# A change to a kernel

A Trainium2 kernel in raw Bass. Each change is traced through the code before it is run; then its result is given, and at the end why.

## The inputs

From the reference program:

~~~python
kernel_name = 'mk_xattn_seq_d1_seqx_r4_c4c494'
~~~

The reference program's inputs, by name, type and shape:

~~~text
x: float32 [32, 128, 512]
ctx_2048: float32 [32, 128, 512]
L0_xattn_ln1_w: float32 [512]
L0_xattn_ln1_b: float32 [512]
L0_xattn_ln2_w: float32 [512]
L0_xattn_ln2_b: float32 [512]
L0_xattn_maa_x: float32 [512]
L0_xattn_maa_w1: float32 [512, 160]
L0_xattn_maa_w2: float32 [5, 32, 512]
L0_xattn_maa_stack: float32 [5, 512]
L0_xattn_time_decay: float32 [512]
L0_xattn_decay_w1: float32 [512, 64]
L0_xattn_decay_w2: float32 [64, 512]
L0_xattn_faaaa: float32 [32, 16]
L0_xattn_Wr: float32 [512, 512]
L0_xattn_Wk: float32 [512, 512]
L0_xattn_Wv: float32 [512, 512]
L0_xattn_Wg: float32 [512, 512]
L0_xattn_Wo: float32 [512, 512]
L0_xattn_gn_w: float32 [512]
L0_xattn_gn_b: float32 [512]
L0_xattn_ffn_maa_k: float32 [512]
L0_xattn_ffn_maa_r: float32 [512]
L0_xattn_ffn_Wk: float32 [512, 512]
L0_xattn_ffn_Wr: float32 [512, 512]
L0_xattn_ffn_Wv: float32 [512, 512]
~~~

## The kernel

This version passes the check below. Parts that the changes do not touch are left out, as marked.

~~~python
from contextlib import ExitStack
import concourse.bass as bass
from concourse import mybir
F32 = mybir.dt.float32
ALU = mybir.AluOpType
ACT = mybir.ActivationFunctionType
AX = mybir.AxisListType
P = 128
E = 512
G = E // P
S = 16
HG = P // S
L = 128
L1 = L + 1
BATCH = 32
NB = 2
TB = NB * L
NBLK = BATCH // NB
MAA = 32
DEC = 64
EPS = 1e-5
UNITS = NB * G
R64B, R16C, R4C, R64A, RST = 0, 64, 160, 256, 320
RMW = R64A - R16C
REC4, END4 = 28, (0, 4, 16, 28)
REC16, END16 = 112, (0, 16, 64, 112)
NK, NR, NBON = 25, 6, 3
LN1W, LN1B, LN2W, LN2B, MAAX, MK, MW, MV, MR, MG, TD, FAAAA, GNW, GNB, FMK, FMR = range(16)
MIXES = {"mixW": (MW, 1, 0, 0), "mixK": (MK, 0, 1, 1), "mixG": (MG, 2, 0, 2),
         "mixR": (MR, 3, 1, 3), "mixV": (MV, 2, 0, 4)}
WR, WK, WV, WG, WO, FWK, FWR, FWV = range(8)
DENSE = {"k": (WK, 1, 1), "g": (WG, 0, 2), "r": (WR, 1, 3), "v": (WV, 0, 4)}
TASKS = ["mixW", "wv", "z", "mixK", "c02_1", "mixG", "decay", "k", "yT", "g", "c1v_1", "mixR",
         "wo", "mixV", "r", "x2T", "v", "xT", "c02_0", "kk", "c1v_0", "rr", "h"]
AHEAD = {name: 1 for name in TASKS} | {
# ... lines 36 to 42 left out
PE_ORDER = ["mixW", "kt0", "V7", "kv0", "wv.0", "aT1", "A0", "wv.1", "z", "V0", "mixK", "c02_1", "A1", "mixG",
# ... lines 44 to 46 left out
ACT_ORDER = ["kt0", "dec0", "att1", "E0", "gn_square", "z", "gn_std", "E1", "decay", "E2", "k", "yT", "g", "vtm1",
             "E3", "kt1", "dec1", "E4", "r", "x2T", "E5", "v", "xT", "E6", "att0", "kk", "vtm0", "rr", "h", "E7"]
DVE_ORDER = ["mixW", "kv0", "attb1", "chain1", "gn_sum", "wv", "gn_var", "mixK", "c02_1", "gn_rec", "mixG",
             "chain1b", "ln1_stats", "ln1", "g", "c1v_1", "mixR", "attb0", "wo", "ln2_stats", "kv1", "mixV",
             "ln2", "chain0", "x2T", "c02_0", "xT", "c1v_0", "chain0b"]
POOL_ORDER = ["mixW", "gn_sub", "rch1", "wv", "mixK", "gn_scale", "mixG", "c02_1", "rch1b", "ln1_stats",
              "yT", "bon1", "mixR", "ln2_stats", "mixV", "rch0", "c02_0", "bon0", "rch0b"]
SP_ORDER = ["x", "M1", "S0", "F1", "M2", "out", "x2", "M3", "M4", "M5", "S1", "F0", "M6", "M7", "M0"]
class Block:
    def __init__(self, reg, mul, off):
        self.reg, self.mul, self.off = reg, mul, off
    def plus(self, n):
        return Block(self.reg, self.mul, self.off + n)
    def index(self):
        return self.off if self.reg is None else self.reg * self.mul + self.off
    def count(self, per, more):
        c = self.off * per + more
        return c if self.reg is None else self.reg * (self.mul * per) + c
    def past(self, per, more):
        return self.reg is not None or self.off * per + more > 0
def build(nc, A):
    ctx = ExitStack()
    with ctx:
        def sb(name, shape, dt=F32):
            return ctx.enter_context(nc.sbuf_tensor(name, shape, dt))
        def sem(name):
            return ctx.enter_context(nc.semaphore(name))
        wts = sb("wts", [P, 8, G, E])
# ... lines 75 to 79 left out
        dec1 = sb("dec1", [P, G, DEC])
        vecs = sb("vecs", [P, 16, G])
        ident = sb("ident", [P, P])
        headall = sb("headall", [P, P])
        consts = sb("consts", [P, 8])
        half, epsc, carry, one = consts[:, 0:2], consts[:, 2:4], consts[:, 4:5], consts[:, 5:6]
        xu = sb("xu", [P, G * TB])
        xt = xu[:, :].rearrange("p (b e) -> p b e", b=NB)
        ut = xu[:, :].rearrange("p (g t) -> p g t", g=G)
        prev1 = sb("prev1", [P, G, NB])
        bst = sb("bst", [P, NB, 6])
        mv1 = sb("mv1", [P, NB, 2])
        rstd1 = sb("rstd1", [P, NB])
        xnT = sb("xnT", [P, G, NB, L1])
        sx = sb("sx", [P, G, TB])
# ... lines 95 to 97 left out
        x5 = [sb(f"x5{p}", [P, G, TB]) for p in range(2)]
# ... lines 99 to 103 left out
        gT = [sb(f"gT{p}", [P, G, TB]) for p in range(2)]
# ... lines 105 to 126 left out
        kk = cen[:, :, :].rearrange("p b e -> p (b e)")
        yT = sb("yT", [P, G, TB])
        sq = yT[:, :, :].rearrange("p g t -> p (g t)")
        prev0 = sb("prev0", [P, G, NB])
        x2 = sb("x2", [P, NB, E])
        bst2 = sb("bst2", [P, NB, 6])
        mv2 = sb("mv2", [P, NB, 2])
        rstd2 = sb("rstd2", [P, NB])
        sx2 = sb("sx2", [P, G, TB])
        yo = sx2[:, :, :].rearrange("p g t -> p (g t)")
        pair = [ctx.enter_context(nc.psum_tensor(f"pair{p}", [P, 2, 512], F32)) for p in range(2)]
        at_ps = ctx.enter_context(nc.psum_tensor("at_ps", [P, 512], F32))
        att_ps = ctx.enter_context(nc.psum_tensor("att_ps", [P, 2, NB, G, 64], F32))
        kv_ps = ctx.enter_context(nc.psum_tensor("kv_ps", [P, E], F32))
        (sel_in, lora_in, setup, x_in, prev1_in, prev0_in, xres_in, out_done,
         stat1, aggr1, eps1, rstd1_ready, xn_ready, prev1_put, xnT_ready, sx_ready, u_ready, h_ready,
         mix_ready, x5_ready, zt_ready, ew_ready, w_ready, k_ready, v_ready, r_ready, sg_ready,
# ... lines 144 to 159 left out
         fin_ready) = [sem(n) for n in (
            "att_ready", "gsum_ready", "gmean_ready", "cen_ready", "sq_ready", "gvar_ready", "gstd_ready",
            "grs_ready", "yn_ready", "yT_ready", "attg_ready", "x2_ready", "stat2", "aggr2", "eps2",
            "rstd2_ready", "xn2_ready", "prev0_put", "xn2T_ready", "sx2_ready", "xk_ready",
            "xr_ready", "relu_ready", "kk_ready", "rr_ready", "y_ready", "fin_ready")]
        done = {name: sem(f"{name}_done") for name in TASKS}
        freed = {
            "xT": [(xnT_ready, 1, 1)], "h": [(h_ready, 1, 1)], "z": [(zt_ready, 1, 1)],
            "decay": [(ew_ready, 1, 1)], "k": [(k_ready, 1, 1)], "v": [(v_ready, 1, 1)],
            "r": [(r_ready, 1, 1)], "g": [(g_ready, 1, 1)],
            "yT": [(yT_ready, 1, 1)], "wo": [(x2_ready, 1, 1)], "x2T": [(xn2T_ready, 1, 1)],
            "kk": [(relu_ready, 1, 1)], "rr": [(rr_ready, 1, 1)], "wv": [(y_ready, 1, 1)],
        }
        for b in range(NB):
            freed[f"c02_{b}"] = [(m2_ready, 2, b + 1)]
            freed[f"c1v_{b}"] = [(m1_ready, 2, b + 1), (vtm_ready, 2, b + 1)]
        for name, (_, _, _, turn_) in MIXES.items():
            freed[name] = [(mix_ready, 5, turn_ + 1)]
        def bank(name, step):
            return pair[(step * len(TASKS) + TASKS.index(name)) % 2]
        def ran(name, step):
            return 0 <= step + AHEAD[name] < NBLK
        def readers_before(name, step, at_):
            t, back = TASKS.index(name), 0
            while True:
                t -= 2
                if t < 0:
                    t, back = t + len(TASKS), back + 1
                    if step - back < -2:
                        return []
                if ran(TASKS[t], step - back):
                    break
            return [(semaphore, at_.plus(AHEAD[TASKS[t]] - back).count(per, more))
                    for semaphore, per, more in freed[TASKS[t]]]
        def units(step):
            return step >= 0 and step < NBLK
        def run(one_step):
            for i in range(-2, NBLK + 2):
                one_step(i, Block(None, 0, i))
        block = ctx.enter_context(nc.Block())
        @block.sync
        def _(sp):
            for dst, src in ((vecs[:, :, :], A["vecs"]), (ident[:, :], A["ident"]),
                             (headall[:, :], A["headall"]), (maa1[:, :, :], A["maa1"])):
                sp.dma_start(dst, src).then_inc(sel_in, 16)
            def load_x(blk):
                if blk.past(1, 0):
                    sp.wait_ge(done["h"], blk.count(1, 0))
                sp.dma_start(xt, A["x"][blk.index()]).then_inc(x_in, 16)
                if blk.past(1, 0):
                    sp.wait_ge(prev1_put, blk.count(1, 0))
                sp.dma_start(prev1[:, :, :], A["prev"][blk.index(), 1]).then_inc(prev1_in, 16)
            def mask(blk, n):
                b, g, p = n // G, n % G, n % 2
                if blk.past(UNITS, n - 1):
                    sp.wait_ge(levels_done, blk.count(UNITS, n - 1))
                sp.wait_ge(rchain, blk.count(2 * NR, NR * (b + 1)))
                for h in range(HG):
                    sp.dma_start(rm[p][S * h:S * (h + 1), h, :], rst[S * h:S * (h + 1), b, g, R16C:R64A])\
                      .then_inc(rm_in[p], 16)
            def load_s0(blk, b):
                if blk.past(UNITS, G * b):
                    sp.wait_ge(read_done, blk.count(UNITS, G * b))
                sp.dma_start(s0[:, :, :], A["s0"][blk.index(), b]).then_inc(s0_in, 16)
            def load_first(blk, b):
                if blk.past(UNITS, 4 * (b + 1) - UNITS):
                    sp.wait_ge(read_done, blk.count(UNITS, 4 * (b + 1) - UNITS))
                sp.dma_start(kvs[b][:, :].rearrange("p (g c) -> p g c", g=G), A["s0"][blk.index(), b])\
                  .then_inc(first_in[b], 16)
            def step(i, at_):
                for name in SP_ORDER:
                    if name in ("F0", "F1"):
                        b = int(name[1:])
                        if units(i + AHEAD[name]):
                            load_first(at_.plus(AHEAD[name]), b)
                    elif name in ("S0", "S1"):
                        if units(i):
                            load_s0(at_, int(name[1:]))
                    elif name == "x":
                        if i == -2:
                            load_x(at_.plus(2))
                            for dst, src in ((maa2[0][:, :], A["maa2a"]), (maa2[1][0:DEC, :], A["maa2a"][DEC:P]),
                                             (maa2[1][DEC:P, :], A["maa2a"][0:DEC]), (dec1[:, :, :], A["dec1"]),
                                             (dec2[0:DEC, :], A["dec2"]), (dec2[DEC:P, :], A["dec2"]),
                                             (maag[DEC:DEC + MAA, :], A["maa2b"]),
                                             (maag[DEC + MAA:P, :], A["maa2b"])):
                                sp.dma_start(dst, src).then_inc(lora_in, 16)
                            for m in (WK, WG, WR, WV, WO, FWK, FWR, FWV):
                                sp.dma_start(wts[:, m, :, :], A["wts"][m]).then_inc(wts_in[m], 16)
                            sp.wait_ge(setup, 12)
                        elif units(i + 2):
                            load_x(at_.plus(2))
                    elif name == "out" and 0 <= i - 2 < NBLK:
                        blk = at_.plus(-2)
                        sp.wait_ge(fin_ready, blk.count(1, 1))
                        sp.dma_start(A["out"][blk.index()], yo.rearrange("p (b e) -> p b e", b=NB))\
                          .then_inc(out_done, 16)
                    elif name == "x2" and units(i - 1):
                        blk = at_.plus(-1)
                        sp.dma_start(x2[:, :, :], A["x"][blk.index()]).then_inc(xres_in, 16)
                        if blk.past(1, 0):
                            sp.wait_ge(prev0_put, blk.count(1, 0))
                        sp.dma_start(prev0[:, :, :], A["prev"][blk.index(), 0]).then_inc(prev0_in, 16)
                    elif name == "M0" and units(i + 1):
                        mask(at_.plus(1), 0)
                    elif name[0] == "M" and name != "M0" and units(i):
                        mask(at_, int(name[1:]))
            run(step)
            sp.wait_ge(out_done, 16 * NBLK)
        @block.gpsimd
        def _(gp):
            gp.memset(half[:, :], -0.5).then_inc(setup, 1)
            gp.memset(one[:, :], 1.0).then_inc(setup, 1)
            for p in range(2):
                gp.memset(rm[p][:, :, :], 0.0).then_inc(setup, 1)
# ... lines 275 to 278 left out
            def rsqrt(semaphore_in, blk, mean_var, eps_sem, out, out_sem):
                gp.wait_ge(semaphore_in, blk.count(2, 2))
                gp.tensor_tensor(out[:, :], mean_var[:, :, 1], epsc[:, :], ALU.add).then_inc(eps_sem, 1)
                gp.wait_ge(eps_sem, blk.count(1, 1))
                gp.tensor_tensor(out[:, :], out[:, :], half[:, :], ALU.pow).then_inc(out_sem, 1)
            def r_leaves(blk, b):
                first = 2 * NR, NR * b
# ... lines 286 to 319 left out
            def stage(name, i, at_):
                a = c = at_.plus(AHEAD[name])
                p = (i + AHEAD[name]) % 2
                if name == "ln1_stats":
                    rsqrt(aggr1, a, mv1, eps1, rstd1, rstd1_ready)
                elif name in MIXES:
                    _, _, q, turn_ = MIXES[name]
                    gp.wait_ge(mix_ready, a.count(5, turn_ + 1))
                    t = x5[q][:, :, :].rearrange("p g (b t) -> p (g b) t", b=NB)
                    gp.tensor_tensor(t, t, xnT[:, :, :, 1:L1].rearrange("p g b t -> p (g b) t"),
                                     ALU.add).then_inc(x5_ready, 1)
                elif name in ("rch0", "rch1"):
                    r_leaves(a, int(name[3]))
                elif name in ("rch0b", "rch1b"):
                    r_blocks(a, int(name[3]))
                elif name in ("c02_0", "c02_1"):
                    b = int(name[-1])
                    leaf = bonv[:, b, :, :].rearrange("p g (f q) -> p (g f) q", q=4)
                    m2 = p2[:, :].rearrange("p (f i j) -> p f i j", i=2, j=2)
                    gp.wait_ge(m2_ready, a.count(2, b + 1))
                    gp.tensor_tensor(leaf[:, :, 2:4], leaf[:, :, 2:4], m2[:, :, :, 0], ALU.add)\
                      .then_inc(bon, 1)
                    gp.wait_ge(bon, a.count(2 * NBON, NBON * b + 1))
                    gp.tensor_tensor(leaf[:, :, 2:4], leaf[:, :, 2:4], m2[:, :, :, 1], ALU.add)\
                      .then_inc(bon, 1)
                elif name in ("bon0", "bon1"):
                    b = int(name[-1])
                    odd = bonv[:, b, :, :].rearrange("p g (f q) -> p (g f) q", q=2)[:, :, 1]
                    gp.wait_ge(m1_ready, a.count(2, b + 1))
                    gp.wait_ge(bon, a.count(2 * NBON, NBON * b + 2))
                    gp.tensor_tensor(odd, odd, p1[:, :], ALU.add).then_inc(bon, 1)
                elif name == "gn_sub":
                    gp.wait_ge(gmean_ready, c.count(1, 1))
                    if c.past(1, 0):
                        gp.wait_ge(done["wv"], c.count(1, 0))
                    gp.tensor_tensor(cen[:, :, :].rearrange("p b (h d) -> p (b h) d", d=S),
                                     axn[:, 0:NB * E].rearrange("p (h d) -> p h d", d=S),
                                     gsum[:, :].unsqueeze(2).broadcast_to([P, NB * G * HG, S]),
                                     ALU.subtract).then_inc(cen_ready, 1)
                elif name == "gn_scale":
                    gp.wait_ge(grs_ready, c.count(1, 1))
                    t = cen[:, :, :].rearrange("p b (h d) -> p (b h) d", d=S)
                    gp.tensor_tensor(t, t, grs[:, :].unsqueeze(2).broadcast_to([P, NB * G * HG, S]),
                                     ALU.mult).then_inc(yn_ready, 1)
                elif name == "yT":
                    gp.wait_ge(yT_ready, c.count(1, 1))
                    gp.wait_ge(g_ready, c.count(1, 1))
                    gp.tensor_tensor(yT[:, :, :], yT[:, :, :], gT[p][:, :, :],
                                     ALU.mult).then_inc(attg_ready, 1)
                elif name == "ln2_stats":
                    rsqrt(aggr2, c, mv2, eps2, rstd2, rstd2_ready)
                elif name == "wv":
                    gp.wait_ge(y_ready, c.count(1, 1))
                    gp.tensor_tensor(yo, yo, x2[:, :, :].rearrange("p b e -> p (b e)"),
                                     ALU.add).then_inc(fin_ready, 1)
            def step(i, at_):
                for name in POOL_ORDER:
                    if ran(name, i):
                        stage(name, i, at_)
            run(step)
        @block.vector
        def _(ve):
            ve.memset(epsc[:, :], EPS).then_inc(setup, 1)
            ve.memset(du[:, :, 0], 1.0).then_inc(setup, 1)
            ve.memset(at_ps[:, :], 0.0).then_inc(setup, 1)
# ... lines 385 to 387 left out
                def turn_(m):
                    return blk.count(2 * NK, NK * b + m)
# ... lines 390 to 474 left out
            def stats(source, blk, bs, stat_sem, mv, aggr_sem):
                for b in range(NB):
                    ve.bn_stats(bs[:, b, :], source[:, b, :]).then_inc(stat_sem, 1)
                ve.wait_ge(stat_sem, blk.count(2, 2))
                ve.memset(carry[:, :], 0.0)
                for b in range(NB):
                    ve.bn_aggr(mv[:, b, :], bs[:, b, :]).then_inc(aggr_sem, 1)
            def normalize(dst, source, mv, rstd, semaphore):
                for b in range(NB):
                    ve.tensor_scalar(dst[:, b, :], source[:, b, :], mv[:, b, 0:1], rstd[:, b:b + 1],
                                     ALU.subtract, ALU.mult).then_inc(semaphore, 1)
            def seqs(x, g):
                return x[:, g, :].rearrange("p (b t) -> p b t", b=NB)
            def stage(name, i, at_):
# ... lines 489 to 589 left out
                elif name == "x2T":
# ... lines 591 to 594 left out
                    ve.tensor_tensor(sx2[:, :, :].rearrange("p g (b t) -> p (g b) t", b=NB),
                                     xn2T[:, :, :, 0:L].rearrange("p g b t -> p (g b) t"),
                                     xn2T[:, :, :, 1:L1].rearrange("p g b t -> p (g b) t"),
                                     ALU.subtract).then_inc(sx2_ready, 1)
                    ve.wait_ge(sx2_ready, c.count(1, 1))
                    for g in range(G):
# ... lines 601 to 608 left out
                    last.then_inc(xr_ready, 1)
                elif name == "wv":
                    ve.wait_ge(done[name], c.count(1, 1))
                    ve.wait_ge(rr_ready, c.count(1, 1))
                    ve.tensor_tensor(yo, ps[:, :, :].rearrange("p a n -> p (a n)"), yo, ALU.mult)\
                      .then_inc(y_ready, 1)
            def step(i, at_):
                for name in DVE_ORDER:
                    if ran(name, i):
                        stage(name, i, at_)
            run(step)
        @block.scalar
        def _(ac):
            ac.wait_ge(sel_in, 16 * 4)
            ac.wait_ge(setup, 12)
            def flat(x):
                return x[:, :, :].rearrange("p g t -> p (g t)")
            def transposed(ps, dst, scale, bias, semaphore, shifted):
                for g in range(G):
                    o = dst[:, g, :, 1:L1] if shifted else dst[:, g, :].rearrange("p (b t) -> p b t", b=NB)
                    last = ac.activation(
                        o, ps[:, g // 2, TB * (g % 2):TB * (g % 2 + 1)].rearrange("p (b t) -> p b t", b=NB),
                        ACT.Identity, bias=vecs[:, bias, g:g + 1], scale=vecs[:, scale, g:g + 1])
                last.then_inc(semaphore, 1)
            def leave(ps, dst, semaphore, function=ACT.Copy):
                ac.activation(dst, ps[:, :, :].rearrange("p a n -> p (a n)"), function)\
                  .then_inc(semaphore, 1)
            def by_batch(ps, dst, semaphore):
                ac.activation(dst[:, :, :, :].rearrange("p b g t -> p g b t"),
                              ps[:, :, :].rearrange("p a (g b t) -> p (a g) b t", g=2, b=NB), ACT.Copy)\
                  .then_inc(semaphore, 1)
            def evict(at_, n):
                ac.wait_ge(levels_done, at_.count(UNITS, n + 1))
                if at_.past(UNITS, n):
                    ac.wait_ge(read_done, at_.count(UNITS, n))
                ac.activation(at[:, :, :], at_ps[:, :].rearrange("p (h t) -> p h t", h=HG), ACT.Copy)\
                  .then_inc(at_ready, 1)
            def stage(name, i, at_):
# ... lines 647 to 695 left out
                elif name in ("kt0", "kt1"):
                    b = int(name[-1])
                    ac.wait_ge(kt_done, a.count(2, b + 1))
                    if a.past(2, b):
                        ac.wait_ge(kv_done, a.count(2, b))
                    ac.activation(kt, kv_ps[0:64, :], ACT.Copy).then_inc(kt_ready, 1)
                elif name in ("dec0", "dec1"):
                    b = int(name[-1])
# ... lines 704 to 706 left out
                        last = ac.activation(kvs[b][:, g * P:(g + 1) * P], kvs[b][:, g * P:(g + 1) * P], ACT.Copy,
                                             scale=du[:, 2 * g, 4:5])
                    last.then_inc(decayed, 1)
                elif name in ("att0", "att1"):
                    b = int(name[-1])
                    ac.wait_ge(aT_done, a.count(2, b + 1))
                    if a.past(1, 0):
                        ac.wait_ge(xr_ready, a.count(1, 0))
                    ac.activation(att[:, b, :], kv_ps[:, :], ACT.Copy).then_inc(att_ready, 1)
                elif name == "gn_square":
                    ac.wait_ge(cen_ready, c.count(1, 1))
                    ac.activation(sq, kk, ACT.Square).then_inc(sq_ready, 1)
                elif name == "gn_std":
                    ac.wait_ge(gvar_ready, c.count(1, 1))
# ... lines 721 to 724 left out
                elif name == "x2T":
                    ac.wait_ge(prev0_in, c.count(16, 16))
                    ac.activation(xn2T[:, :, :, 0], prev0[:, :, :], ACT.Copy).then_inc(prev0_put, 1)
                    transposed(ps, xn2T, LN2W, LN2B, xn2T_ready, True)
                elif name == "kk":
                    leave(ps, kk, relu_ready, ACT.Relu)
                    ac.wait_ge(relu_ready, c.count(1, 1))
                    ac.activation(kk, kk, ACT.Square).then_inc(kk_ready, 1)
                elif name == "rr":
                    leave(ps, yo, rr_ready, ACT.Sigmoid)
            def step(i, at_):
                for name in ACT_ORDER:
                    if name[0] == "E":
                        if units(i):
                            evict(at_, int(name[1:]))
                    elif ran(name, i):
                        stage(name, i, at_)
            run(step)
        @block.tensor
        def _(pe):
            pe.wait_ge(sel_in, 16 * 4)
            pe.wait_ge(setup, 12)
            def levels(at_, n):
                b, g, p = n // G, n % G, n % 2
                if g == 0:
                    pe.wait_ge(kchain, at_.count(2 * NK, NK * (b + 1)))
                pe.wait_ge(rm_in[p], at_.count(16 * HG * UNITS // 2, 16 * HG * (n // 2 + 1)))
                if at_.past(UNITS, n):
                    pe.wait_ge(at_ready, at_.count(UNITS, n))
# ... lines 754 to 774 left out
            def turn_k(at_, b):
                pe.wait_ge(kchain, at_.count(2 * NK, NK * (b + 1)))
                if at_.past(2, b - 1):
                    pe.wait_ge(att_ready, at_.count(2, b - 1))
                if at_.past(2, b):
                    pe.wait_ge(kvs_ready, at_.count(2, b))
                for g in range(G):
                    last = pe.transpose(kv_ps[:, g * P:(g + 1) * P], k64[:, 64 * g:64 * g + P], ident[:, :])
                last.then_inc(kt_done, 1)
            def outer(at_, b):
                pe.wait_ge(kt_ready, at_.count(2, b + 1))
                pe.wait_ge(vtm_ready, at_.count(2, b + 1))
                for g in range(G):
                    v = bass.AP(vtm[b], g * 2 * P, [[2 * E, 64], [64, G], [48, 2], [1, S]])
                    last = pe.matmul(kv_ps[:, g * P:(g + 1) * P], kt[:, g * P:(g + 1) * P], v,
                                     start=True, stop=True)
                last.then_inc(kv_done, 1)
            def turn_att(at_, b):
                pe.wait_ge(attT_ready, at_.count(2, b + 1))
                pe.wait_ge(kvs_ready, min(at_.count(2, b + 2), 2 * NBLK))
                if at_.past(2, b):
                    pe.wait_ge(att_ready, at_.count(2, b))
                for g in range(G):
                    last = pe.transpose(kv_ps[:, g * P:(g + 1) * P], bonv[:, b, g, :], ident[:, :])
                last.then_inc(aT_done, 1)
            def read_out(at_, n):
                b, g = n // G, n % G
                o = att_ps[:, :, b, g, :]
                if g == 0:
                    pe.wait_ge(kvs_ready, at_.count(2, b + 1))
                    pe.wait_ge(s0_in, at_.count(32, 16 * (b + 1)))
                    pe.wait_ge(rchain, at_.count(2 * NR, NR * (b + 1)))
                    if at_.past(2, b - 1):
                        pe.wait_ge(attT_ready, at_.count(2, b - 1))
                pe.matmul(o[:, 0, :], s0[:, g, :], rst[:, b, g, R64A:RST], start=(g == 0), stop=False,
                          skip_group_check=True)
                pe.matmul(o[:, 1, :], kvs[b][:, g * P:(g + 1) * P], rst[:, b, g, R64B:R16C], start=(g == 0),
                          stop=False, skip_group_check=True)
                pe.wait_ge(at_ready, at_.count(UNITS, n + 1))
                for odd in range(2):
                    for quad in range(4):
                        h = 2 * quad + odd
                        first = (g * HG + h) * 32
                        for c in range(2):
                            rows_ = slice(64 * c, 64 * c + 64)
                            last = pe.matmul(o[32 * quad:32 * quad + 32, c, :],
                                             vtm[b][rows_, first:first + 32], at[rows_, h, :], start=False,
                                             stop=(g == G - 1), skip_group_check=True)
                last.then_inc(read_done, 1)
            def columns(ps, m, source, part):
                for g in (2 * part, 2 * part + 1):
                    for k in range(G):
                        last = pe.matmul(ps[:, g // 2, TB * (g % 2):TB * (g % 2 + 1)],
                                         wts[:, m, k, g * P:(g + 1) * P], source[:, k, :],
                                         start=(k == 0), stop=(k == G - 1))
                return last
            def rows(ps, m, source, b):
                for k in range(G):
                    last = pe.matmul(ps[:, b, :], source[:, k, b * L:(b + 1) * L], wts[:, m, k, :],
                                     start=(k == 0), stop=(k == G - 1))
                return last
            def turn(ps, source):
                for g in range(G):
                    for b in range(NB):
                        n = TB * (g % 2) + b * L
                        last = pe.transpose(ps[:, g // 2, n:n + L], source(g, b), ident[:, :])
                return last
            def stage(name, i, at_, part):
# ... lines 843 to 921 left out
                elif name == "kk":
                    if i == 1 and part == 0:
                        pe.wait_ge(wts_in[FWK], 16)
                    pe.wait_ge(xk_ready, c.count(1, 1))
                    last = columns(ps, FWK, yT, part)
                elif name == "rr":
                    if i == 1 and part == 0:
                        pe.wait_ge(wts_in[FWR], 16)
                    pe.wait_ge(xr_ready, c.count(1, 1))
                    last = rows(ps, FWR, sx2, part)
                elif name == "wv":
                    if i == 2 and part == 0:
                        pe.wait_ge(wts_in[FWV], 16)
                    pe.wait_ge(kk_ready, c.count(1, 1))
                    last = rows(ps, FWV, kk.rearrange("p (g t) -> p g t", g=G), part)
                if part == parts - 1:
                    last.then_inc(done[name], 1)
            def step(i, at_):
                for item in PE_ORDER:
                    name, _, part = item.partition(".")
                    if name == "V7":
                        if units(i - 1):
                            read_out(at_.plus(-1), 7)
                    elif name in ("kt0", "kt1"):
                        if units(i):
                            turn_k(at_, int(name[2:]))
                    elif name in ("kv0", "kv1"):
                        if units(i):
                            outer(at_, int(name[2:]))
                    elif name in ("aT0", "aT1"):
                        if ran(name, i):
                            turn_att(at_.plus(AHEAD[name]), int(name[2:]))
                    elif name[0] == "A":
                        if units(i):
                            levels(at_, int(name[1:]))
                    elif name[0] == "V":
                        if units(i):
                            read_out(at_, int(name[1:]))
                    elif ran(name, i):
                        stage(name, i, at_, int(part or 0))
            run(step)
def kernel(**inputs):
# ... lines 964 to 968 left out
    def tiles(m):
        return m.reshape(G, P, m.shape[1]).transpose(1, 0, 2)
    x, ctxt = t["x"], t["ctx_2048"]
    prev = ctxt[:, 0:2, :].reshape(NBLK, NB, 2, G, P).transpose(0, 2, 4, 3, 1)
# ... lines 973 to 978 left out
    vecs = [w["ln1_w"], w["ln1_b"], w["ln2_w"], w["ln2_b"], w["maa_x"], *w["maa_stack"],
            w["time_decay"], w["faaaa"].reshape(E), w["gn_w"], w["gn_b"],
            w["ffn_maa_k"], w["ffn_maa_r"]]
# ... lines 982 to 985 left out
        "wts": np.stack([tiles(m) for m in mats]),
        "maa1": tiles(np.concatenate([w["maa_w1"][:, 0:4 * MAA], w["maa_w1"][:, 0:2 * MAA],
                                      w["maa_w1"][:, 4 * MAA:]], axis=1)), "maa2a": w["maa_w2"][0:4].reshape(P, E), "maa2b": w["maa_w2"][4],
        "dec1": tiles(w["decay_w1"]), "dec2": w["decay_w2"],
# ... lines 990 to 995 left out
    A = {k[3:]: nc.dram_tensor(k, v.shape, F32, kind="ExternalInput").ap() for k, v in arrays.items()}
    out = nc.dram_tensor("out_0", (NBLK, L, NB, E), F32, kind="ExternalOutput")
# ... lines 998 to 1003 left out
~~~

## The check

Each version is built for the chip and then run in the instruction-level simulator with its race detector on. The run must end, and the outputs must be finite and agree with the reference within bounds. A version can fail by a data race, a semaphore race, a deadlock, NaN or inf, wrong values, a read of memory that it has not written, or a refusal by the build. The simulator fills memory that was never written with NaN and refuses most reads of bytes that still belong to an earlier tile.

## Change 1, to the kernel above

~~~diff
--- before.py
+++ after.py
@@ -52,6 +52,26 @@
 POOL_ORDER = ["mixW", "gn_sub", "rch1", "wv", "mixK", "gn_scale", "mixG", "c02_1", "rch1b", "ln1_stats",
               "yT", "bon1", "mixR", "ln2_stats", "mixV", "rch0", "c02_0", "bon0", "rch0b"]
 SP_ORDER = ["x", "M1", "S0", "F1", "M2", "out", "x2", "M3", "M4", "M5", "S1", "F0", "M6", "M7", "M0"]
+LAST = NBLK - 1
+POST = ("gn_sum", "gn_sub", "gn_square", "gn_var", "gn_std", "gn_rec", "gn_scale", "yT", "wo", "ln2_stats",
+        "ln2", "x2T", "kk", "rr", "wv")
+PE_LAST = {LAST: ["kt0", "V7", "kv0", "wv.0", "aT1", "A0", "wv.1", "V0", "A1", "c02_1", "V1", "c1v_1", "A2", "V2",
+                  "A3", "V3", "yT", "kt1", "wo.0", "kv1", "wo.1", "aT0", "A4", "V4", "yT@0", "A5", "V5", "x2T", "A6", "V6",
+                  "wo@0", "A7", "V7+", "kk.0", "aT1+", "kk.1", "x2T@0", "rr.0", "rr.1", "kk@0", "yT@1", "rr@0"],
+           LAST + 1: ["wv.0", "wo@1", "wv.1", "wv@0", "x2T@1", "kk@1", "rr@1", "wv@1"]}
+ACT_LAST = {LAST: ["kt0", "dec0", "att1", "E0", "gn_square", "gn_std", "E1", "vtm1", "E2", "E3", "yT", "kt1", "dec1",
+                   "att0", "E4", "gn_square@0", "gn_std@0", "E5", "yT@0", "x2T", "E6", "E7", "att1+", "kk",
+                   "gn_square@1", "x2T@0", "gn_std@1", "rr", "kk@0", "yT@1", "rr@0"],
+            LAST + 1: ["x2T@1", "kk@1", "rr@1"]}
+DVE_LAST = {LAST: ["kv0", "attb1", "chain1", "gn_sum", "wv", "gn_var", "c02_1", "gn_rec", "c1v_1", "chain1b",
+                   "attb0", "gn_sum@0", "kv1", "gn_var@0", "gn_rec@0", "wo", "ln2_stats", "ln2", "x2T", "wo@0",
+                   "ln2_stats@0", "attb1+", "ln2@0", "gn_sum@1", "gn_var@1", "x2T@0", "gn_rec@1"],
+            LAST + 1: ["wo@1", "ln2_stats@1", "ln2@1", "wv", "x2T@1", "wv@0", "wv@1"]}
+POOL_LAST = {LAST: ["gn_sub", "rch1", "wv", "c02_1", "gn_scale", "bon1", "yT", "rch1b", "gn_sub@0", "gn_scale@0",
+                    "ln2_stats", "yT@0", "ln2_stats@0", "gn_sub@1", "gn_scale@1", "yT@1"],
+             LAST + 1: ["ln2_stats@1", "wv"]}
+SP_LAST = {LAST: ["M1", "S0", "F1", "M2", "out", "x2", "x2@0", "x2@1", "M3", "M4", "M5", "S1", "M6", "M7"],
+           LAST + 1: ["out", "out@0", "out@1"]}
 class Block:
     def __init__(self, reg, mul, off):
         self.reg, self.mul, self.off = reg, mul, off
@@ -133,7 +153,14 @@
         mv2 = sb("mv2", [P, NB, 2])
         rstd2 = sb("rstd2", [P, NB])
         sx2 = sb("sx2", [P, G, TB])
+        tgs = sb("tgs", [P, NB, G * HG])
         yo = sx2[:, :, :].rearrange("p g t -> p (g t)")
+        tatt = x5[0][:, :, :].rearrange("p g t -> p (g t)").rearrange("p (b e) -> p b e", b=NB)
+        tcen = x5[1][:, :, :].rearrange("p g t -> p (g t)").rearrange("p (b e) -> p b e", b=NB)
+        tsq = gT[(LAST + 1) % 2][:, :, :].rearrange("p g t -> p (g t)").rearrange("p (b e) -> p b e", b=NB)
+        tx2 = sx[:, :, :].rearrange("p g t -> p (g t)").rearrange("p (b e) -> p b e", b=NB)
+        tyT = xu[:, :].rearrange("p (g t) -> p g t", g=G)
+        tsx = w[:, :, :, :].rearrange("p b g t -> p (b g t)").rearrange("p (b g t) -> p b g t", b=NB, g=G)
         pair = [ctx.enter_context(nc.psum_tensor(f"pair{p}", [P, 2, 512], F32)) for p in range(2)]
         at_ps = ctx.enter_context(nc.psum_tensor("at_ps", [P, 512], F32))
         att_ps = ctx.enter_context(nc.psum_tensor("att_ps", [P, 2, NB, G, 64], F32))
@@ -163,6 +190,13 @@
             "rstd2_ready", "xn2_ready", "prev0_put", "xn2T_ready", "sx2_ready", "xk_ready",
             "xr_ready", "relu_ready", "kk_ready", "rr_ready", "y_ready", "fin_ready")]
         done = {name: sem(f"{name}_done") for name in TASKS}
+        tdone = {name: sem(f"t_{name}_done") for name in ("yT", "wo", "x2T", "kk", "rr", "wv")}
+        (t_xres_in, t_gsum, t_gmean, t_cen, t_sq, t_gvar, t_gstd, t_grs, t_yn, t_yT, t_attg, t_x2, t_stat, t_aggr,
+         t_eps, t_rstd, t_xn2, t_put, t_xn2T, t_sx2, t_xk, t_xr, t_relu, t_kk, t_rr, t_y, t_fin) = [sem(n) for n in (
+            "t_xres_in", "t_gsum", "t_gmean", "t_cen", "t_sq", "t_gvar", "t_gstd", "t_grs", "t_yn", "t_yT", "t_attg",
+            "t_x2", "t_stat", "t_aggr", "t_eps", "t_rstd", "t_xn2", "t_put", "t_xn2T", "t_sx2", "t_xk", "t_xr",
+            "t_relu", "t_kk", "t_rr", "t_y", "t_fin")]
+        t_prev_in = sem("t_prev_in")
         freed = {
             "xT": [(xnT_ready, 1, 1)], "h": [(h_ready, 1, 1)], "z": [(zt_ready, 1, 1)],
             "decay": [(ew_ready, 1, 1)], "k": [(k_ready, 1, 1)], "v": [(v_ready, 1, 1)],
@@ -175,22 +209,28 @@
             freed[f"c1v_{b}"] = [(m1_ready, 2, b + 1), (vtm_ready, 2, b + 1)]
         for name, (_, _, _, turn_) in MIXES.items():
             freed[name] = [(mix_ready, 5, turn_ + 1)]
+        def ran(name, step):
+            blk = step + AHEAD[name]
+            return 0 <= blk < NBLK and not (blk == LAST and name in POST)
+        turns = []
+        for step_ in range(-2, NBLK + 2):
+            names_ = ["wv", "c02_1", "c1v_1", "yT", "wo", "x2T", "kk", "rr"] if step_ == LAST else TASKS
+            for name_ in names_:
+                if ran(name_, step_):
+                    which = (step_ * len(TASKS) + TASKS.index(name_)) % 2 if step_ < LAST else int(name_ == "c02_1")
+                    turns.append((name_, step_, which))
+        turn_of = {(name_, step_): n for n, (name_, step_, _) in enumerate(turns)}
         def bank(name, step):
-            return pair[(step * len(TASKS) + TASKS.index(name)) % 2]
-        def ran(name, step):
-            return 0 <= step + AHEAD[name] < NBLK
+            return pair[turns[turn_of[name, step]][2]]
+        def bank_t(b, q):
+            return pair[1][:, q, :] if b == 0 else att_ps[:, q, :, :, :].rearrange("p b g t -> p (b g t)")
         def readers_before(name, step, at_):
-            t, back = TASKS.index(name), 0
-            while True:
-                t -= 2
-                if t < 0:
-                    t, back = t + len(TASKS), back + 1
-                    if step - back < -2:
-                        return []
-                if ran(TASKS[t], step - back):
-                    break
-            return [(semaphore, at_.plus(AHEAD[TASKS[t]] - back).count(per, more))
-                    for semaphore, per, more in freed[TASKS[t]]]
+            n = turn_of[name, step]
+            for name_, step_, which in reversed(turns[:n]):
+                if which == turns[n][2]:
+                    return [(semaphore, at_.plus(AHEAD[name_] + step_ - step).count(per, more))
+                            for semaphore, per, more in freed[name_]]
+            return []
         def units(step):
             return step >= 0 and step < NBLK
         def run(one_step):
@@ -227,8 +267,19 @@
                 sp.dma_start(kvs[b][:, :].rearrange("p (g c) -> p g c", g=G), A["s0"][blk.index(), b])\
                   .then_inc(first_in[b], 16)
             def step(i, at_):
-                for name in SP_ORDER:
-                    if name in ("F0", "F1"):
+                for name in SP_LAST.get(i, SP_ORDER if i < LAST else []):
+                    if "@" in name:
+                        b = int(name[-1])
+                        if name[0] == "x":
+                            sp.wait_ge(mix_ready, 5 * NBLK)
+                            sp.dma_start(tx2[:, b, :], A["x"][LAST, :, b, :]).then_inc(t_xres_in, 16)
+                            if b == 0:
+                                sp.wait_ge(prev1_put, NBLK)
+                                sp.dma_start(prev1[:, :, :], A["prev"][LAST, 0]).then_inc(t_prev_in, 16)
+                        else:
+                            sp.wait_ge(t_fin, b + 1)
+                            sp.dma_start(A["out"][LAST, :, b, :], tatt[:, b, :]).then_inc(out_done, 16)
+                    elif name in ("F0", "F1"):
                         b = int(name[1:])
                         if units(i + AHEAD[name]):
                             load_first(at_.plus(AHEAD[name]), b)
@@ -265,7 +316,7 @@
                     elif name[0] == "M" and name != "M0" and units(i):
                         mask(at_, int(name[1:]))
             run(step)
-            sp.wait_ge(out_done, 16 * NBLK)
+            sp.wait_ge(out_done, 16 * (NBLK + 1))
         @block.gpsimd
         def _(gp):
             gp.memset(half[:, :], -0.5).then_inc(setup, 1)
@@ -372,9 +423,34 @@
                     gp.wait_ge(y_ready, c.count(1, 1))
                     gp.tensor_tensor(yo, yo, x2[:, :, :].rearrange("p b e -> p (b e)"),
                                      ALU.add).then_inc(fin_ready, 1)
+            def tail(name, b):
+                heads = slice(0, G * HG)
+                if name == "gn_sub":
+                    gp.wait_ge(t_gmean, b + 1)
+                    gp.tensor_tensor(tcen[:, b, :].rearrange("p (h d) -> p h d", d=S),
+                                     tatt[:, b, :].rearrange("p (h d) -> p h d", d=S),
+                                     tgs[:, b, heads].unsqueeze(2).broadcast_to([P, G * HG, S]),
+                                     ALU.subtract).then_inc(t_cen, 1)
+                elif name == "gn_scale":
+                    gp.wait_ge(t_grs, b + 1)
+                    t = tcen[:, b, :].rearrange("p (h d) -> p h d", d=S)
+                    gp.tensor_tensor(t, t, tgs[:, b, heads].unsqueeze(2).broadcast_to([P, G * HG, S]),
+                                     ALU.mult).then_inc(t_yn, 1)
+                elif name == "yT":
+                    gp.wait_ge(t_yT, b + 1)
+                    part = slice(b * L, (b + 1) * L)
+                    gp.tensor_tensor(tyT[:, :, part], tyT[:, :, part], gT[LAST % 2][:, :, part],
+                                     ALU.mult).then_inc(t_attg, 1)
+                elif name == "ln2_stats":
+                    gp.wait_ge(t_aggr, b + 1)
+                    gp.tensor_tensor(rstd1[:, b:b + 1], mv1[:, b, 1:2], epsc[:, 0:1], ALU.add).then_inc(t_eps, 1)
+                    gp.wait_ge(t_eps, b + 1)
+                    gp.tensor_tensor(rstd1[:, b:b + 1], rstd1[:, b:b + 1], half[:, 0:1], ALU.pow).then_inc(t_rstd, 1)
             def step(i, at_):
-                for name in POOL_ORDER:
-                    if ran(name, i):
+                for name in POOL_LAST.get(i, POOL_ORDER if i < LAST else []):
+                    if "@" in name:
+                        tail(name[:-2], int(name[-1]))
+                    elif ran(name, i):
                         stage(name, i, at_)
             run(step)
         @block.vector
@@ -612,9 +688,62 @@
                     ve.wait_ge(rr_ready, c.count(1, 1))
                     ve.tensor_tensor(yo, ps[:, :, :].rearrange("p a n -> p (a n)"), yo, ALU.mult)\
                       .then_inc(y_ready, 1)
+            def tail(name, b):
+                part = slice(b * L, (b + 1) * L)
+                if name == "gn_sum":
+                    ve.wait_ge(att_ready, 2 * LAST + b + 1)
+                    ve.tensor_reduce(tgs[:, b, :], tatt[:, b, :].rearrange("p (h d) -> p h d", d=S), AX.X, ALU.add)\
+                      .then_inc(t_gsum, 1)
+                    ve.wait_ge(t_gsum, b + 1)
+                    ve.tensor_scalar(tgs[:, b, :], tgs[:, b, :], 1.0 / S, None, ALU.mult).then_inc(t_gmean, 1)
+                elif name == "gn_var":
+                    ve.wait_ge(t_sq, b + 1)
+                    ve.tensor_reduce(tgs[:, b, :], tsq[:, b, :].rearrange("p (h d) -> p h d", d=S), AX.X, ALU.add)\
+                      .then_inc(t_gvar, 1)
+                elif name == "gn_rec":
+                    ve.wait_ge(t_gstd, b + 1)
+                    ve.reciprocal(tgs[:, b, :], tgs[:, b, :]).then_inc(t_grs, 1)
+                elif name == "wo":
+                    ve.wait_ge(tdone["wo"], b + 1)
+                    ve.wait_ge(t_xres_in, 16 * (b + 1))
+                    ve.tensor_tensor(tx2[:, b, :], bank_t(b, 1), tx2[:, b, :], ALU.add).then_inc(t_x2, 1)
+                elif name == "ln2_stats":
+                    ve.wait_ge(t_x2, b + 1)
+                    ve.bn_stats(bst[:, b, :], tx2[:, b, :]).then_inc(t_stat, 1)
+                    ve.wait_ge(t_stat, b + 1)
+                    ve.memset(carry[:, :], 0.0)
+                    ve.bn_aggr(mv1[:, b, :], bst[:, b, :]).then_inc(t_aggr, 1)
+                elif name == "ln2":
+                    ve.wait_ge(t_rstd, b + 1)
+                    ve.tensor_scalar(tcen[:, b, :], tx2[:, b, :], mv1[:, b, 0:1], rstd1[:, b:b + 1],
+                                     ALU.subtract, ALU.mult).then_inc(t_xn2, 1)
+                elif name == "x2T":
+                    ve.wait_ge(t_put, b + 1)
+                    ve.wait_ge(t_xn2T, b + 1)
+                    ve.tensor_tensor(tsx[:, b, :, :], xnT[:, :, b, 0:L], xnT[:, :, b, 1:L1], ALU.subtract)\
+                      .then_inc(t_sx2, 1)
+                    ve.wait_ge(t_sx2, b + 1)
+                    for g in range(G):
+                        last = ve.scalar_tensor_tensor(tyT[:, g, part], tsx[:, b, g, :], vecs[:, FMK, g:g + 1],
+                                                       xnT[:, g, b, 1:L1], ALU.mult, ALU.add)
+                    last.then_inc(t_xk, 1)
+                    for g in range(G):
+                        last = ve.scalar_tensor_tensor(tsx[:, b, g, :], tsx[:, b, g, :], vecs[:, FMR, g:g + 1],
+                                                       xnT[:, g, b, 1:L1], ALU.mult, ALU.add)
+                    last.then_inc(t_xr, 1)
+                elif name == "wv":
+                    ve.wait_ge(tdone["wv"], b + 1)
+                    ve.wait_ge(t_rr, b + 1)
+                    ve.tensor_tensor(tatt[:, b, :], bank_t(b, 1), tatt[:, b, :], ALU.mult).then_inc(t_y, 1)
+                    ve.wait_ge(t_y, b + 1)
+                    ve.tensor_tensor(tatt[:, b, :], tatt[:, b, :], tx2[:, b, :], ALU.add).then_inc(t_fin, 1)
             def step(i, at_):
-                for name in DVE_ORDER:
-                    if ran(name, i):
+                for name in DVE_LAST.get(i, DVE_ORDER if i < LAST else []):
+                    if "@" in name:
+                        tail(name[:-2], int(name[-1]))
+                    elif name == "attb1+":
+                        stage("attb1", i + 1, at_.plus(1))
+                    elif ran(name, i):
                         stage(name, i, at_)
             run(step)
         @block.scalar
@@ -710,6 +839,10 @@
                 elif name in ("att0", "att1"):
                     b = int(name[-1])
                     ac.wait_ge(aT_done, a.count(2, b + 1))
+                    if a.off == LAST:
+                        ac.wait_ge(done["v"], NBLK)
+                        ac.activation(tatt[:, b, :], kv_ps[:, :], ACT.Copy).then_inc(att_ready, 1)
+                        return
                     if a.past(1, 0):
                         ac.wait_ge(xr_ready, a.count(1, 0))
                     ac.activation(att[:, b, :], kv_ps[:, :], ACT.Copy).then_inc(att_ready, 1)
@@ -732,9 +865,48 @@
                     ac.activation(kk, kk, ACT.Square).then_inc(kk_ready, 1)
                 elif name == "rr":
                     leave(ps, yo, rr_ready, ACT.Sigmoid)
+            def tail(name, b):
+                part = slice(b * L, (b + 1) * L)
+                if name == "gn_square":
+                    ac.wait_ge(t_cen, b + 1)
+                    if b == 0:
+                        ac.wait_ge(attg_ready, LAST)
+                    ac.activation(tsq[:, b, :], tcen[:, b, :], ACT.Square).then_inc(t_sq, 1)
+                elif name == "gn_std":
+                    ac.wait_ge(t_gvar, b + 1)
+                    ac.activation(tgs[:, b, :], tgs[:, b, :], ACT.Sqrt, bias=epsc[:, 0:1], scale=1.0 / S)\
+                      .then_inc(t_gstd, 1)
+                elif name == "yT":
+                    ac.wait_ge(tdone["yT"], b + 1)
+                    for g in range(G):
+                        last = ac.activation(tyT[:, g, part], bank_t(b, 0)[:, g * L:(g + 1) * L], ACT.Identity,
+                                             bias=vecs[:, GNB, g:g + 1], scale=vecs[:, GNW, g:g + 1])
+                    last.then_inc(t_yT, 1)
+                elif name == "x2T":
+                    if b == 0:
+                        ac.wait_ge(t_prev_in, 16)
+                        ac.wait_ge(x5_ready, 5 * NBLK)
+                    ac.activation(xnT[:, :, b, 0], prev1[:, :, b], ACT.Copy).then_inc(t_put, 1)
+                    ac.wait_ge(tdone["x2T"], b + 1)
+                    for g in range(G):
+                        last = ac.activation(xnT[:, g, b, 1:L1], bank_t(b, 0)[:, g * L:(g + 1) * L], ACT.Identity,
+                                             bias=vecs[:, LN2B, g:g + 1], scale=vecs[:, LN2W, g:g + 1])
+                    last.then_inc(t_xn2T, 1)
+                elif name == "kk":
+                    ac.wait_ge(tdone["kk"], b + 1)
+                    ac.activation(tcen[:, b, :], bank_t(b, 1), ACT.Relu).then_inc(t_relu, 1)
+                    ac.wait_ge(t_relu, b + 1)
+                    ac.activation(tcen[:, b, :], tcen[:, b, :], ACT.Square).then_inc(t_kk, 1)
+                elif name == "rr":
+                    ac.wait_ge(tdone["rr"], b + 1)
+                    ac.activation(tatt[:, b, :], bank_t(b, 0), ACT.Sigmoid).then_inc(t_rr, 1)
             def step(i, at_):
-                for name in ACT_ORDER:
-                    if name[0] == "E":
+                for name in ACT_LAST.get(i, ACT_ORDER if i < LAST else []):
+                    if "@" in name:
+                        tail(name[:-2], int(name[-1]))
+                    elif name == "att1+":
+                        stage("att1", i + 1, at_.plus(1))
+                    elif name[0] == "E":
                         if units(i):
                             evict(at_, int(name[1:]))
                     elif ran(name, i):
@@ -936,10 +1108,54 @@
                     last = rows(ps, FWV, kk.rearrange("p (g t) -> p g t", g=G), part)
                 if part == parts - 1:
                     last.then_inc(done[name], 1)
+            def tail(name, b):
+                tok = slice(b * L, (b + 1) * L)
+                if name == "yT":
+                    pe.wait_ge(t_yn, b + 1)
+                    if b == 0:
+                        pe.wait_ge(m2_ready, 2 * NBLK)
+                    else:
+                        pe.wait_ge(attT_ready, 2 * NBLK)
+                    for g in range(G):
+                        last = pe.transpose(bank_t(b, 0)[:, g * L:(g + 1) * L], tcen[:, b, g * P:(g + 1) * P],
+                                            ident[:, :])
+                elif name == "wo":
+                    pe.wait_ge(t_attg, b + 1)
+                    for k in range(G):
+                        last = pe.matmul(bank_t(b, 1), tyT[:, k, tok], wts[:, WO, k, :],
+                                         start=(k == 0), stop=(k == G - 1))
+                elif name == "x2T":
+                    pe.wait_ge(t_xn2, b + 1)
+                    for g in range(G):
+                        last = pe.transpose(bank_t(b, 0)[:, g * L:(g + 1) * L], tcen[:, b, g * P:(g + 1) * P],
+                                            ident[:, :])
+                elif name == "kk":
+                    pe.wait_ge(t_xk, b + 1)
+                    for g in range(G):
+                        for k in range(G):
+                            last = pe.matmul(bank_t(b, 1)[:, g * L:(g + 1) * L], wts[:, FWK, k, g * P:(g + 1) * P],
+                                             tyT[:, k, tok], start=(k == 0), stop=(k == G - 1))
+                elif name == "rr":
+                    pe.wait_ge(t_xr, b + 1)
+                    for k in range(G):
+                        last = pe.matmul(bank_t(b, 0), tsx[:, b, k, :], wts[:, FWR, k, :],
+                                         start=(k == 0), stop=(k == G - 1))
+                elif name == "wv":
+                    pe.wait_ge(t_kk, b + 1)
+                    for k in range(G):
+                        last = pe.matmul(bank_t(b, 1), tcen[:, b, k * L:(k + 1) * L], wts[:, FWV, k, :],
+                                         start=(k == 0), stop=(k == G - 1))
+                last.then_inc(tdone[name], 1)
             def step(i, at_):
-                for item in PE_ORDER:
+                for item in PE_LAST.get(i, PE_ORDER if i < LAST else []):
                     name, _, part = item.partition(".")
-                    if name == "V7":
+                    if "@" in name:
+                        tail(name[:-2], int(name[-1]))
+                    elif name == "V7+":
+                        read_out(at_, 7)
+                    elif name == "aT1+":
+                        turn_att(at_, 1)
+                    elif name == "V7":
                         if units(i - 1):
                             read_out(at_.plus(-1), 7)
                     elif name in ("kt0", "kt1"):
~~~

### Trace

1. Hunks in diff order.
 - Order tables: `LAST = 15` (NBLK = 32/2 = 16), `POST`, and separate PE/ACT/DVE/POOL/SP orders for steps 15 and 16.
 - Buffers: new `tgs` [128, 2, 32]. Views `tatt` on x5[0], `tcen` on x5[1], `tsq` on gT[0], `tx2` on sx, `tyT` on xu, `tsx` on w.
 - Semaphores: 6 `tdone`, 27 `t_*`, 1 `t_prev_in`, so 34 more.
 - `ran`, `turns`, `bank`, `bank_t`, `readers_before`: choice of pair bank and the reader waits.
 - SP: `x2@b`, `out@b`, final `out_done` count.
 - Pool, DVE, ACT, PE: `tail(name, b)` per batch for block 15, plus "attb1+", "att1+", "V7+", "aT1+"; att stage writes `tatt` when `a.off == LAST`.

2. Space and PSUM. `tgs` costs 2*32*4 = 256 bytes per partition; the full total cannot be formed from printed lines. PSUM is pair 4 banks, at_ps 1, att_ps 2*2*4*64*4 = 4096 bytes or 2 banks, kv_ps 1: still 8. Each `bank_t(b, q)` is 512 fp32, one bank.

3. Bank turns. At step 15 the turn list is wv, c02_1, c1v_1, yT, wo, x2T, kk, rr; PE_LAST issues them in that order. `int(name_ == "c02_1")` puts c02_1 on pair[1] and the rest on pair[0]. For c1v_1 the previous pair[0] turn is wv, so it gets y_ready. For yT it is c1v_1, giving m1_ready and vtm_ready at 32. Is pair[1] free for the tail? yT@0 has `pe.wait_ge(m2_ready, 2 * NBLK)`, the reader of c02_1. That holds.

4. Bank reuse in the tail, b = 0. x2T@0 overwrites bank (1,0) after ACT's yT@0 read: t_xn2 comes after t_x2, wo@0, t_attg, t_yT. kk@0 overwrites (1,1) after DVE's wo@0 read, since t_x2 precedes t_xn2. rr@0 needs t_xr, which follows t_xn2T. wv@0 needs t_kk, after the Relu read. For b = 1, `pe.wait_ge(attT_ready, 2 * NBLK)` has both att_ps parts read out.

5. Aliased SBUF. `tatt`: ACT waits `done["v"] >= 16` before the first write, and the other readers of x5 (z, k, g, r) stand earlier in PE order, whose matmuls complete in order. `tsq` on gT[0]: last reader is Pool yT of block 14, covered by `attg_ready >= 15`. `tx2` on sx: `mix_ready >= 80` covers five mixes times 16. `xnT`: `x5_ready >= 80` covers the last Pool adds. gT[1] is read by Pool yT@b without a direct g_ready 16, but the chain passes t_grs from DVE's gn_rec@b, issued after DVE's g on a strict FIFO queue. No race in these.

6. Now waits against queue order at step 15. DVE_LAST[15] is: kv0, attb1, chain1, gn_sum, wv, gn_var, c02_1, gn_rec, c1v_1, chain1b, attb0, gn_sum@0, kv1, gn_var@0, ... The old order had attb0, wo, ln2_stats, kv1. Question: can `gn_sum@0` finish while kv1 stands behind it?

7. What gn_sum@0 waits for: `ve.wait_ge(att_ready, 2 * LAST + b + 1)` = 31. att_ready is incremented once per att stage on ACT: blocks 0 to 14 give 30, so the 31st is att0 of block 15. That stage starts with `ac.wait_ge(aT_done, a.count(2, b + 1))` = 2*15 + 1 = 31.

8. aT_done 31 comes from PE's turn_att for block 15, b = 0, item "aT0" in PE_LAST[15]. Its waits are:
 - attT_ready >= 31, from attb0, which precedes gn_sum@0 on DVE;
 - `pe.wait_ge(kvs_ready, min(at_.count(2, b + 2), 2 * NBLK))` = min(30 + 2, 32) = 32;
 - att_ready >= 30, from att1 of block 14.

9. Who brings kvs_ready to 32? The incrementing line is inside the part of DVE `stage` that is left out. The printed uses fix its meaning: turn_k waits `kvs_ready >= 2i + b` before overwriting kv_ps, and read_out waits `2i + b + 1` before using kvs[b]. It is thus two counts per block, one after each update of kvs[b] from kv_ps. Items kv0 and kv1 occur on PE (`outer`, which increments kv_done) and in the DVE order only; ACT's dec stage increments `decayed`, and SP's load uses first_in. The count of block 15, b = 1 is the 32nd and belongs to DVE kv1. It cannot come from another block, because PE's outer(at_, 1) at step 15 is what produces that product and 32 is the total for 16 blocks.

10. Walk the state at step 15. DVE: kv0 takes kvs_ready to 31, attb0 takes attT_ready to 31, then DVE stops at att_ready 31 with the value 30. PE: kt1 needs kvs_ready 31 and att_ready 30, both met; wo.0, kv1 and wo.1 have no dependence on a later DVE item (wo needs attg_ready for block 14 from Pool, whose inputs come earlier). PE reaches aT0 and needs kvs_ready 32, value 31. ACT reaches att0 and needs aT_done 31, value 30. DVE's kv1 is behind gn_sum@0 on an in-order queue.

11. The cycle is DVE gn_sum@0 → ACT att0 → PE aT0 → DVE kv1 → behind gn_sum@0. Would another AHEAD for aT0 open it? If "aT0" at step 15 meant block 14, PE_LAST[16] has no aT0, so block 15's aT0 would never be issued. Could the step be rescued by the old min clip? That clip to 32 changes only block 15, b = 1 (33 → 32), not b = 0. In the old order DVE reached kv1 with no wait on att0, so this loop did not exist.

12. Remaining places, briefly. out_done: 15 full outputs plus 2 halves = 17 = NBLK + 1. "att1+" and "aT1+" name block 15, b = 1, given the shift of one block for item att1. SP's `x2@1` has no prev load and needs none, since `prev[LAST, 0]` holds both batches. Each new operand engine is legal: Pool's tail touches SBUF only.

13. Weighing: no race or refusal appears in the printed lines before step 15, and the cycle in step 11 stands on every schedule. The only unseen link is the DVE line that increments kvs_ready, strongly fixed by its waits. The forecast is a hang in block 15, with DVE, ACT and PE waiting on each other.

Verdict before the run: it deadlocks (chance of passing: 5 in 100).

### Result

The version deadlocked.

~~~text
DeadlockException: Deadlock detected!
simulate(): machine quiescent with 20 timeline(s) still parked — deadlock:
  core 0 I-1597: parked on SemWait { wait: SyncWait { sync_type: semaphore, id: 135, ant_name: Some("levels_done"), wait_mode: sem_ge_imm, wait_value: Some(125), wait_reg: None }, receive_overhead_ns: 0 }
  core 0 I-19432: parked on SemWait { wait: SyncWait { sync_type: semaphore, id: 141, ant_name: Some("kvs_ready"), wait_mode: sem_ge_imm, wait_value: Some(32), wait_reg: None }, receive_overhead_ns: 12 }
  core 0 I-2668: parked on SemWait { wait: SyncWait { sync_type: semaphore, id: 217, ant_name: Some("t_gmean"), wait_mode: sem_ge_imm, wait_value: Some(1), wait_reg: None }, receive_overhead_ns: 35 }
[cut]
~~~

## Trying a fix

Steps 7 to 11 found it: PE's aT0 parks on `kvs_ready` 32, Pool's `gn_sub@0` on `t_gmean` 1, SP's M6 on `levels_done` 125; the rest is cut. DVE needs kv1 before `gn_sum@0`. Separately, DVE's wait on `t_xres_in` is set to 32, the total of both loads.

~~~diff
--- before.py
+++ after.py
@@ -65,5 +65,5 @@
             LAST + 1: ["x2T@1", "kk@1", "rr@1"]}
 DVE_LAST = {LAST: ["kv0", "attb1", "chain1", "gn_sum", "wv", "gn_var", "c02_1", "gn_rec", "c1v_1", "chain1b",
-                   "attb0", "gn_sum@0", "kv1", "gn_var@0", "gn_rec@0", "wo", "ln2_stats", "ln2", "x2T", "wo@0",
+                   "attb0", "kv1", "gn_sum@0", "gn_var@0", "gn_rec@0", "wo", "ln2_stats", "ln2", "x2T", "wo@0",
                    "ln2_stats@0", "attb1+", "ln2@0", "gn_sum@1", "gn_var@1", "x2T@0", "gn_rec@1"],
             LAST + 1: ["wo@1", "ln2_stats@1", "ln2@1", "wv", "x2T@1", "wv@0", "wv@1"]}
@@ -706,5 +706,5 @@
                 elif name == "wo":
                     ve.wait_ge(tdone["wo"], b + 1)
-                    ve.wait_ge(t_xres_in, 16 * (b + 1))
+                    ve.wait_ge(t_xres_in, 16 * NB)
                     ve.tensor_tensor(tx2[:, b, :], bank_t(b, 1), tx2[:, b, :], ALU.add).then_inc(t_x2, 1)
                 elif name == "ln2_stats":
~~~

With kv1 first, PE's `outer` depends on ACT's kt1 and vtm1, not on block 15's att0, so `kvs_ready` should reach 32 and release aT0, att0 and `gn_sum@0`. The later tail items form no cycle in the printed orders. Both residual loads are issued before the tail, so waiting for 32 is satisfiable. A hidden race in the aliased buffers or in left-out stages remains the main risk. Chance of passing: 82 in 100.

The patched version passed the check.

The run confirms that swapping `"kv1"` and `"gn_sum@0"` ends the deadlock, in the simulator; the patched version was not run on a chip. It cures the fault by order alone and keeps the change. The hunk `ve.wait_ge(t_xres_in, 16 * NB)` was never run alone, so the run does not prove it. With it, batch 0's residual add waits explicitly for batch 1's load too.

## Why change 1 failed

The deciding rule comes from the code: an item cannot wait for an event that needs a later item of its own in-order queue. The Trainium skill's page "PSUM — Partial Sum Buffer" gives VectorE a strict FIFO queue. In the kernel before the change, no item that DVE issued between attb0 and kv1 needed block 15's att0. A chip would hang too.

The trace in hindsight. The forecast was right, and steps 8 to 11 decided it. Step 9 inferred the left-out line that raises `kvs_ready`; the parked wait and the passing swap make that inference sound. Step 13 called that line the only unseen link, but the `AHEAD` entries that place aT0 and att0 in block 15 at step 15 are left out too. Steps 3 and 12 leaned on left-out AHEAD entries, and step 5 on left-out producers and PE_ORDER lines. Step 5 left `tcen`, `tyT` and `tsx` without a closing wait; the patched version keeps those views, and the simulator reported no fault in them. The trace did not look at the two residual loads that share `t_xres_in`. The second is ordered neither after the first load's increments nor after DVE's wait for batch 0.

To carry over. When per-engine order lists are rewritten for a last step, trace each new item's wait back through the other engines, and check that no increment it needs is issued later on the item's own queue.
